# A change to a kernel

A Trainium2 kernel in raw Bass. Each change is traced through the code before it is run; then its result is given, and at the end why.

## The inputs

From the reference program:

~~~python
kernel_name = 'mk_early_fusion_d1_tok_img768_r4_27a20b'
~~~

The reference program's inputs, by name, type and shape:

~~~text
x: float32 [16, 3, 112, 112]
txt: float32 [16, 128, 192]
L0_tok_W: float32 [768, 192]
L0_tok_b: float32 [192]
L0_tok_cls_token: float32 [1, 1, 192]
L0_attn_w_qkv: float32 [576, 192]
L0_attn_b_qkv: float32 [576]
L0_attn_w_out: float32 [192, 192]
L0_attn_b_out: float32 [192]
L0_ffn_router_w: float32 [8, 192]
L0_ffn_probe_w: float32 [24, 192]
L0_ffn_router_emb: float32 [8, 24]
L0_ffn_fatigue: float32 [8]
L0_ffn_energy: float32 [8]
L0_ffn_w_fast1: float32 [8, 192, 768]
L0_ffn_w_slow1: float32 [8, 192, 768]
L0_ffn_h_fast1: float32 [8, 192, 768]
L0_ffn_m_gate1: float32 [8]
L0_ffn_b1: float32 [8, 768]
L0_ffn_w_fast2: float32 [8, 768, 192]
L0_ffn_w_slow2: float32 [8, 768, 192]
L0_ffn_h_fast2: float32 [8, 768, 192]
L0_ffn_m_gate2: float32 [8]
L0_ffn_b2: float32 [8, 192]
~~~

## The kernel

This version passes the check below. Parts that the changes do not touch are left out, as marked.

~~~python
from contextlib import ExitStack
import numpy as np
import concourse.bass as bass
from concourse import mybir
F32 = mybir.dt.float32
F32R = mybir.dt.float32r
I32 = mybir.dt.int32
U32 = mybir.dt.uint32
ALU = mybir.AluOpType
ACT = mybir.ActivationFunctionType
AX = mybir.AxisListType
B = 16
PS = 16
GRID = 7
NPATCH = GRID * GRID
TXT = 128
T = 1 + NPATCH + TXT
HT = T // 2
N = B * T
C = 192
CA, CT = 128, 64
NH, HD = 12, 16
PAIRS = NH // 2
UNITS = 2 * PAIRS
UR = 4
KC = 3 * PS * PS // 128
E, H, TOPK, DR = 8, 768, 2, 24
HC = H // 128
CAP = N + 128
BLOCKS = (TOPK * N + E * 127) // 128
LIST_TILES = -(-N // 128)
SR = 96
SPARE = E * CAP + 8 * 128
ROWS = SPARE + 8 * (SR - T // 2)
HH = H // 2
UPC = H + HH + HC
WCOLS = UPC + HC * C
ROW = C + 2
OW = -(-3 * T // 32) * 32
RC = 2 * E + DR
SCALE = HD ** -0.5
NTOK = B * GRID
NBUF = 3
HP = 96
K_ID, K_TRI = 0, 128
K_ONE = K_TRI + HT
K_DESC = K_ONE + 128
K_BASE = K_DESC + 4 * E
K_TOK = K_BASE + 4 * E
K_JJ = K_TOK + 4
K_KK = K_JJ + BLOCKS
K_CUM = K_KK + LIST_TILES
K_REAL = K_CUM + E * E
K_SPARE = K_REAL + 1
K_COLS = K_SPARE + 8
def shape_constants():
# ... lines 57 to 60 left out
    c[:, K_DESC:K_DESC + 4 * E] = np.tile(E - np.arange(E), 4)
    c[:, K_BASE:K_BASE + 4 * E] = np.tile(CAP * np.arange(E), 4)
# ... lines 63 to 76 left out
def build_program(nc, x, txt, tok_w, tok_b, cls, w_qkv, b_qkv, w_out, b_out, router_w, probe_w, router_emb,
# ... lines 78 to 80 left out
    with ctx:
        def sb(name, shape, dt=F32):
            return ctx.enter_context(nc.sbuf_tensor(name, shape, dt))
        def pb(name, shape, dt=F32):
            return ctx.enter_context(nc.psum_tensor(name, shape, dt))
        def sem(name):
            return ctx.enter_context(nc.semaphore(name))
        def sems(name, n):
            return [sem(f"{name}{i}") for i in range(n)]
        h_dram = nc.dram_tensor("h_tokens", [N + 8, C], F32, kind="Internal").ap()
        emb_dram = nc.dram_tensor("patch_rows", [B * GRID, GRID, C], F32, kind="Internal").ap()
        slots_dram = nc.dram_tensor("slots", [ROWS, ROW], F32, kind="Internal").ap()
# ... lines 93 to 96 left out
        stage_s = sb("stage_s", [128, WCOLS])
# ... lines 98 to 136 left out
        rt = sb("rt", [HT, 4, RC])
# ... lines 138 to 185 left out
        def p_route(): return pV[0:HT, 384:384 + 2 * RC]
        def p_project(i): return pX[:, i * T:(i + 1) * T] if i < 2 else pR[:, T:2 * T]
        def p_rank(): return pV[0:HT, 464:464 + 4 * E]
# ... lines 189 to 193 left out
        slow_up_in, slow_down_in, hebb_in = (sem(n) for n in ("slow_up_in", "slow_down_in", "hebb_in"))
        fast_in = sems("fast_in", 2)
        v_pre, a_pre, t_pre, g_pre = sem("v_pre"), sem("a_pre"), sem("t_pre"), sem("g_pre")
# ... lines 197 to 206 left out
        x2T_ps, x2T_ok, rt_ps, rt_cp, rt_sq, rt_ss, rt_pow = (sem(n) for n in (
            "x2T_ps", "x2T_ok", "rt_ps", "rt_cp", "rt_sq", "rt_ss", "rt_pow"))
# ... lines 209 to 213 left out
        (dl_ok, ed_ok, rank_ps, row_ok, col_ok, pick_sum, sc_done, up_prep, down_prep) = (sem(n) for n in (
            "dl_ok", "ed_ok", "rank_ps", "row_ok", "col_ok", "pick_sum", "sc_done", "up_prep", "down_prep"))
# ... lines 216 to 220 left out
        FIRST, LAST = -2, B + 5
        WARM_FILL, WARM_DRAIN = 22, 14
        QK_DMAS = 9
        def settle(eng):
            eng.sem_inc(settled, 1)
        def run_steps(step):
            for s in range(FIRST, LAST + 1):
                step(s)
        def batch(s, off):
            b = s - off
            return b if 0 <= b < B else None
        def on(b):
            return b is not None
        def n(b, back=0):
            return b + 1 - back
        def un(b, u, back=0):
            return UNITS // UR * (b - back) + u // UR + 1
        def turns(b, k):
            return b // k + 1
        def weight_turn(s):
            return (s - 3) // 2 if s % 2 and 3 <= s < 3 + 2 * E else None
        def pair_of(s):
            return s // 2 - 2 if s % 2 == 0 and 6 <= s < 6 + B else None
        def expert_loads(dst, wA, wB, e):
            ee = slice(e, e + 1)
            A = wA[ee].rearrange("a k h -> (a k) h")
            tail = A[CA:C, :].rearrange("c (x n) -> x c n", x=2)
            return ((dst[:, 0:H], A[0:CA, :]), (dst[:, H:H + HH], tail),
                    (dst[:, UPC:].rearrange("p (k c) -> p k c", k=HC), wB[ee].rearrange("a (k p) c -> p (a k) c", p=128)))
        def expert(e):
            return experts[:, e, :]
        scratch = experts[:].rearrange("p e w -> p (e w)")
        XP = 3 * PS * PS * GRID
        S_SMALL = WCOLS
        S_EMB = S_SMALL + 720
        S_TOKW = S_EMB + GRID * C + C
        S_PT = S_TOKW + KC * C
        S_XP = S_PT + KC * NTOK * 2
# ... lines 259 to 279 left out
        PRE_LO = (2, 4)
        PRE_X = PRE_LO[1] + 2
        PRE_SS = PRE_X + 2
        PRE_EMBN = PRE_SS + 5
        PRE_NT = PRE_EMBN + 1
        PRE_V = PRE_NT + 4
        PRE_STAGE, PRE_T, PRE_G = 11, 5, 3
        def patch_views(c):
            src = xp3[:, c * PS * PS * GRID:(c + 1) * PS * PS * GRID].rearrange("p (i w j) -> p w i j", i=PS, w=GRID)
            return src, xq3.rearrange("p (w c i j) -> p w c i j", w=GRID, c=3, i=PS)[:, :, c]
        block = ctx.enter_context(nc.Block())
        @block.sync
        def _(sp):
# ... lines 293 to 312 left out
            sp.dma_start(slots_dram[E * CAP:SPARE, :].rearrange("(k p) c -> p k c", p=128),
                         empty[:].unsqueeze(1).to_broadcast([128, 8, ROW])).then_inc(s_dummy, 16)
            sp.dma_start(out[N:N + 128, :], empty[:, 0:C]).then_inc(s_dummy, 16)
            sp.wait_ge(emb_ok, GRID)
            hdp = hd3[:, 1:1 + NPATCH, :].rearrange("b (h w) c -> b h w c", h=GRID)
            sp.dma_start(emb_dram, emb).then_inc(s_emb_st, 16)
            sp.wait_ge(s_emb_st, 16)
            sp.dma_start(hd3[:, 1:1 + NPATCH, :], emb_dram.rearrange("(b h) w c -> b (h w) c", h=GRID)).then_inc(s_hd, 16)
            sp.wait_ge(s_hd, 64)
            def load_rows(dst, b, done):
                for a in range(2):
                    sp.dma_start(dst[:, a, :], h_dram[b * T + a * HT:b * T + a * HT + HP, :]).then_inc(done, 16)
            def load_hA(b):
                if b >= 2:
                    sp.wait_ge(xn_ok, n(b, 2))
                load_rows(hA[b % 2], b, hA_in[b % 2])
            def load_fast(e):
                for dst, src in expert_loads(expert(e), w_fast1, w_fast2, e):
                    sp.dma_start(dst, src).then_inc(fast_in[e % 2], 16)
            def load_slow(e, parts, done):
                for dst, src in expert_loads(stage_s, w_slow1, w_slow2, e)[parts]:
                    sp.dma_start(dst, src).then_inc(done, 16)
            def spread_heads(f):
                q, k = qpack[f % NBUF], kdiag[f % NBUF]
                done = qk_in[f % NBUF]
                for tile, ready, q_parts, k_parts in ((qk_hi, qk_hi_ok, (0, 2), (0, 1)), (qk_lo, qk_lo_ok, (1,), (2,))):
                    sp.wait_ge(ready, 3 * n(f))
                    for g in q_parts:
                        sp.dma_start(q[32 * g:32 * g + 32].rearrange("x (w c) t -> x w (c t)", w=2).bitcast(F32),
                                     tile[0:64].rearrange("x c t -> x (c t)").bitcast(F32)).then_inc(done, 16)
                    for g in k_parts:
                        for a in range(2):
                            sp.dma_start(k[32 * g + 16 * a:32 * g + 16 * a + 16, :, a, :].rearrange(
                                "x (w c) t -> x w c t", w=2).bitcast(F32),
                                tile[64 + 32 * a:96 + 32 * a].bitcast(F32)).then_inc(done, 16)
            def step(s):
                a2, f, g, r1 = (batch(s, o) for o in (-2, 0, 1, 3))
# ... lines 350 to 354 left out
                        settle(sp)
                        sp.wait_ge(h2_out[r1 % 2], 32 * (r1 // 2))
                    load_rows(hR[r1 % 2], r1, hR_in[r1 % 2])
                if s == 3:
                    sp.wait_ge(a_pre, PRE_STAGE)
                    sp.wait_ge(t_pre, PRE_T)
                    sp.wait_ge(v_pre, PRE_V)
                    sp.wait_ge(g_pre, PRE_G)
                if on(f):
                    if f >= NBUF:
                        sp.wait_ge(st_ps[(UNITS - 1) % UR], un(f - NBUF, UNITS - 1))
# ... lines 366 to 376 left out
                    for r0, r9 in ((0, 80), (80, HT)):
                        sp.dma_start(out[r1 * T:r1 * T + T, :].rearrange("(a p) c -> p a c", a=2)[r0:r9],
                                     hR[r1 % 2][r0:r9]).then_inc(h2_out[r1 % 2], 16)
                e = weight_turn(s + 2)
                if on(e):
                    if e > 1:
                        sp.wait_ge(hebb_in, 48 * (e - 1))
                    load_fast(e)
                e = weight_turn(s - 1)
                if on(e):
                    if e:
                        sp.wait_ge(up_prep, e)
                    load_slow(e, slice(0, 2), slow_up_in)
                    if e:
                        sp.wait_ge(down_prep, e)
                    load_slow(e, slice(2, 3), slow_down_in)
            run_steps(step)
            sp.wait_ge(tab_ok, 1)
# ... lines 395 to 399 left out
            def load_tile(j, r, guard):
                row = sp.value_load(tabi[0:1, bass.ds(j, 1)], min_val=0, max_val=SPARE - 128)
                if guard:
                    sp.wait_ge(idx_ok, j - 3)
                    sp.wait_ge(sx_ps, j - 3)
                sp.dma_start(xs[r][:], slots_dram[bass.ds(row, 128), :]).then_inc(xs_in[r], 16)
# ... lines 406 to 413 left out
        def _(pe):
            mm = nc.tensor.matmul
            tr = nc.tensor.transpose
            def keep_warm(k, bank=pX):
                for _ in range(k):
                    mm(bank[:, 0:128], ident, ident, start=True, stop=True)
            pe.wait_ge(s_kon, 16)
            pe.wait_ge(a_pre, 3)
            for g in range(3):
                tr(pS[0][:, g * 128:(g + 1) * 128], wqk_in[:, g, 0:128], ident)
                last = tr(pS[1][:, g * 128:(g + 1) * 128], wqk_in[:, g, 128:256], ident)
            last.then_inc(t_pre, 1)
            for g in range(2):
                tr(pT[0][:, g * 96:(g + 1) * 96], wv_in[:, g, 0:128], ident[0:96, 0:96])
# ... lines 428 to 435 left out
            def transpose_patches(w):
                banks = pS if w % 2 == 0 else (pQ, pR)
                if w > 1:
                    pe.wait_ge(patch_ta, w - 1)
                    pe.wait_ge(patch_tv, w - 1)
                for k in range(KC):
                    c0 = (w * KC + k) * 128
                    last = tr(banks[k // 3][:, (k % 3) * NTOK:(k % 3 + 1) * NTOK], xq3[:, c0:c0 + 128], ident[0:NTOK, 0:NTOK])
                last.then_inc(patch_tr, 1)
# ... lines 445 to 466 left out
            def step(s):
                pr, f, g, bk, r1, r0 = (batch(s, o) for o in (-1, 0, 1, 2, 3, 4))
                k = pair_of(s)
                def scores(u):
                    p, a = u // 2, u % 2
                    if u == 0:
                        pe.wait_ge(qk_in[g % NBUF], 16 * QK_DMAS * turns(g, NBUF))
                    if u >= 2:
                        pe.wait_ge(mx_ok[(u - 2) % UR], un(g, u - 2))
                    elif g:
                        pe.wait_ge(mT_ok, n(g, 1))
                        pe.wait_ge(mx_ok[(UNITS - 1) % UR], un(g, UNITS - 1, 1))
                    mm(pS[u % 2][0:HT, 0:2 * T], qpack[g % NBUF][0:96, p, a * HT:(a + 1) * HT], kdiag[g % NBUF][0:96, p, :, :],
                       start=True, stop=True).then_inc(s_ps[u % UR], 1)
# ... lines 481 to 493 left out
                def values(u):
                    p, a = u // 2, u % 2
                    pe.wait_ge(ex_ok[u % UR], un(bk, u))
                    if u == 0:
                        pe.wait_ge(va_ok, n(bk))
                        if bk == 0:
                            pe.wait_ge(a_pre, PRE_STAGE)
                        else:
                            pe.wait_ge(o_cp, 2 * bk)
                    for hh in range(2):
                        h = 2 * p + hh
                        gg, j = h // 4, h % 4
                        dst = (pQ[:, gg * T:(gg + 1) * T] if gg < 2 else pR[:, 0:T])[32 * j:32 * j + 32]
                        last = mm(dst, vaug[bk % NBUF][:, a, h, :], probs[:, u % UR, hh, :], start=(a == 0), stop=(a == 1))
                    last.then_inc(pv_ok[u % UR], 1)
                def project(i):
                    if i == 0:
                        pe.wait_ge(xT_lo, n(f))
                    if i == 2 and on(r1):
                        pe.wait_ge(o_cp, 2 * n(r1))
                    w = slice(i * 128, (i + 1) * 128)
                    o = p_project(i)
                    mm(o, wqkv_hi[:, w], xa_hi[:], start=True, stop=False)
                    mm(o, wqkv_lo[:, w], xa_hi[:], start=False, stop=False)
                    mm(o, wqkv_hi[:, w], xa_lo[:], start=False, stop=False)
                    mm(o, wqkv_t1[:, w], xt[:], start=False, stop=False)
                    mm(o, wqkv_t2[:, w], xt[:], start=False, stop=True).then_inc(qk_ps, 1)
                def project_v(a_):
                    if a_ == 0:
                        pe.wait_ge(qk_lo_ok, 3 * f + 2)
                        if f == 0:
                            pe.wait_ge(v_pre, PRE_V)
                    t = slice(a_ * HT, (a_ + 1) * HT)
                    o = pX[0:HT, a_ * C:(a_ + 1) * C]
                    mm(o, xa_hi[:, t], wqkv_hi[:, 2 * C:], start=True, stop=False)
                    mm(o, xa_hi[:, t], wqkv_lo[:, 2 * C:], start=False, stop=False)
                    mm(o, xa_lo[:, t], wqkv_hi[:, 2 * C:], start=False, stop=False)
                    mm(o, xt[:, t], wqkv_t1[:, 2 * C:], start=False, stop=False)
                    last = mm(o, xt[:, t], wqkv_t2[:, 2 * C:], start=False, stop=True)
                    if a_ == 1:
                        last.then_inc(v_ps, 1)
                def transpose_rows(bank, src):
                    for a_ in range(2):
                        tr(bank[:, a_ * HT:(a_ + 1) * HT], src[:, a_, 0:CA], ident[0:HT, 0:HT])
                        last = tr(bank[0:CT, T + a_ * HT:T + (a_ + 1) * HT], src[:, a_, CA:C], ident[0:HT, 0:HT])
                    return last
                SCORES = ((0, 1), (2,), (3, 4), (5,), (6, 7), (8,), (9, 10), (11,), (), (), (), ())
                if s == 2:
                    keep_warm(WARM_FILL, pT[0])
                for u in range(UNITS):
# ... lines 544 to 554 left out
                        values(u - 1)
                    if u < 3 and on(f):
                        project(u)
                    if u == 4 and on(r0):
                        pe.wait_ge(xn2_ok, n(r0))
                        if s >= 7:
                            pe.wait_ge(rank_ok, (s - 1) // 2 - 2)
                        transpose_rows(pV, xn2[:, r0 % 4]).then_inc(x2T_ps, 1)
                    if u in (5, 6) and on(f):
                        project_v(u - 5)
                    if u == 6 and on(r0):
                        pe.wait_ge(x2T_ok, n(r0))
                        for a_ in range(2):
                            dst = p_route()[:, a_ * RC:(a_ + 1) * RC]
                            mm(dst, xn2T[:, 0, a_ * HT:(a_ + 1) * HT], wroute[:, 0, :], start=True, stop=False)
                            last = mm(dst, xn2T[:, 1, a_ * HT:(a_ + 1) * HT], wroute[:, 1, :], start=False, stop=True)
                        last.then_inc(rt_ps, 1)
                    if u == 8 and on(g):
                        pe.wait_ge(mx_ok[(UNITS - 1) % UR], un(g, UNITS - 1))
                        pe.wait_ge(mx_ok[(UNITS - 2) % UR], un(g, UNITS - 2))
                        tr(pS[0][0:2 * NH, 0:HT], mx[:].rearrange("p h k a -> p (h k a)"), ident[0:HT, 0:HT]).then_inc(mT_ps, 1)
                    if u == 8 and on(r1):
                        pe.wait_ge(o_ok, n(r1))
                        if on(r0):
                            pe.wait_ge(rt_cp, n(r0))
                        for a_ in range(2):
                            for gg in range(3):
# ... lines 582 to 591 left out
                    if u == 10 and on(k):
# ... lines 593 to 595 left out
                        if on(r0):
                            pe.wait_ge(rt_cp, n(r0))
                        mm(p_rank(), kon[0:HT, K_TRI:K_TRI + HT], hot[:, 0, :, :], start=True, stop=False)
                        mm(p_rank(), kon[0:HT, K_TRI:K_TRI + HT], hot[:, 1, :, :], start=False, stop=False)
# ... lines 600 to 608 left out
            U = [pS, pT]
            def transpose_slots(j, r, t, guard):
                pe.wait_ge(xs_in[r], 16 * t + 16)
                if guard:
                    pe.wait_ge(sx_ok, 3 * j)
                tr(pX[:, 0:128], xs[r][:, 0:CA], ident)
                tr(pX[0:CT, 128:256], xs[r][:, CA:C], ident).then_inc(sx_ps, 1)
# ... lines 616 to 631 left out
            def down(j, par, guard, ew):
                if guard:
                    pe.wait_ge(ys_ok, j)
                for k in range(HC):
                    if k % 3 == 0:
                        pe.wait_ge(hid_ok, 2 * j + 1 + k // 3)
                    c0 = UPC + k * C
                    last = mm(pV[:, 0:C], hid[par][:, k * 128:(k + 1) * 128],
                              experts[:, bass.ds(ew, 1), c0:c0 + C].rearrange("p a w -> p (a w)"),
                              start=(k == 0), stop=(k == HC - 1))
                last.then_inc(y2_ps, 1)
            def expert_of(j):
                return pe.value_load(tabi[0:1, bass.ds(BLOCKS + j, 1)], min_val=0, max_val=E - 1)
# ... lines 645 to 650 left out
            def ffn(t, r, guard, ahead=2):
                j, par = 4 * t + r, r % 2
                e = expert_of(j)
                if ahead:
                    up(j + 1, 1 - par, guard)
                if ahead > 1:
                    transpose_slots(j + 2, (r + 2) % 4, t + (r + 2) // 4, True)
                down(j, par, guard, e)
# ... lines 659 to 666 left out
        def _(act):
# ... lines 668 to 705 left out
            def step(s):
                pr, f, g, bk, r0 = (batch(s, o) for o in (-1, 0, 1, 2, 4))
                k = pair_of(s)
                def slot_channels(c):
                    if c == 0 and k > 1:
                        act.wait_ge(sc_done, 128 * (k - 1))
                    i = (2 * k - 2) % 4
                    sc.copy(slot_rows[0:HT, :, c, 0:C], xn2[:, i:i + 2].rearrange("p b a c -> p (b a) c")).then_inc(slot_cp, 1)
                for u in range(UNITS):
                    if on(bk):
# ... lines 716 to 732 left out
                    if u in (2, 3) and on(f):
                        act.wait_ge(qk_ps, 3 * f + (2 if u == 2 else 3))
                        if f and u == 2:
                            act.wait_ge(qk_in[(f - 1) % NBUF], 16 * QK_DMAS * turns(f - 1, NBUF))
                        for i in ((0, 1) if u == 2 else (2,)):
                            sc.activation(qk_hi[:, i, :], p_project(i), ACT.Identity,
                                          bias=bqk[:, i:i + 1]).then_inc(qk_hi_ok, 1)
                    if u == 5 and on(r0):
                        act.wait_ge(x2T_ps, n(r0))
                        if r0:
                            act.wait_ge(rt_ps, n(r0, 1))
                        sc.copy(xn2T[:, 0, :], pV[:, 0:T])
                        sc.copy(xn2T[0:CT, 1, :], pV[0:CT, T:2 * T]).then_inc(x2T_ok, 1)
                    if u == 4 and on(k):
                        slot_channels(0)
                    if u == 6 and on(pr):
                        act.wait_ge(ln1_pow, n(pr))
                        if pr:
                            act.wait_ge(xT_ps, n(pr, 1))
                        rs = rs1[pr % 2]
                        for a in range(2):
                            last = sc.activation(xn[:, a, :], hA[pr % 2][0:HT, a, :], ACT.Identity,
                                                 bias=rs[:, a, 2:3], scale=rs[:, a, 1:2])
                        last.then_inc(xn_ok, 1)
                    if u == 7 and on(r0):
                        act.wait_ge(rt_ps, n(r0))
                        if r0 >= 2:
                            act.wait_ge(lin_ok, r0 // 2)
                        sl = slice(2 * (r0 % 2), 2 * (r0 % 2) + 2)
                        sc.copy(rt[:, sl, :], p_route().rearrange("p (a r) -> p a r", a=2)).then_inc(rt_cp, 1)
                    if u == 7 and on(f):
                        act.wait_ge(v_ps, n(f))
                        sc.copy(vaug[f % NBUF].rearrange("p a h d -> p (a h) d")[:, :, 0:HD],
# ... lines 766 to 769 left out
                    if u == 8 and on(g):
                        act.wait_ge(mT_ps, n(g))
                        if g:
                            act.wait_ge(m_in[(g - 1) % NBUF], 32 * turns(g - 1, NBUF))
                        sc.mul(mT[:], pS[0][0:2 * NH, 0:HT], -1.0).then_inc(mT_ok, 1)
                    if u == 8 and on(k):
                        slot_channels(1)
                    if u == 9 and on(pr):
# ... lines 778 to 782 left out
                        sc.copy(xa_hi[:], pX[:, 0:T])
                        sc.copy(xt[0:CT, :], pX[0:CT, T:2 * T]).then_inc(xT_hi, 1)
                    if u == 10 and on(bk):
                        act.wait_ge(pv_ok[7 % UR], un(bk, 7))
                        if bk:
                            act.wait_ge(o_tr_ok, n(bk, 1))
                        sc.copy(o_raw[:, 0:2 * T], pQ[:, 0:2 * T]).then_inc(o_cp, 1)
                if on(bk):
                    act.wait_ge(pv_ok[(UNITS - 1) % UR], un(bk, UNITS - 1))
                    sc.copy(o_raw[:, 2 * T:3 * T], pR[:, 0:T]).then_inc(o_cp, 1)
            act.wait_ge(v_pre, PRE_V)
            run_steps(step)
            def tile(j, par, guard):
                act.wait_ge(sx_ps, j + 1)
                if guard:
                    act.wait_ge(u_ps, j - 1)
                sc.copy(sxa[par], pX[:, 0:128]).then_inc(sx_ok, 1)
                for x_ in range(2):
                    sc.copy(sxt[par][CT * x_:CT * x_ + CT, :], pX[0:CT, 128:256]).then_inc(sx_ok, 1)
            def relu_tile(j, par, guard):
                act.wait_ge(u_ps, j + 1)
                act.wait_ge(w1_ok, j + 1)
                if guard:
                    act.wait_ge(hid_ok, 2 * (j - 1))
                for k in range(HC):
                    ins = sc.activation(relu[par][:, k * 128:(k + 1) * 128],
                                        (pS if k < 3 else pT)[par][:, (k % 3) * 128:(k % 3 + 1) * 128],
                                        ACT.Relu, bias=up_w[par][:, H + HH + k:H + HH + k + 1])
                    if k % 3 == 2:
                        ins.then_inc(relu_ok, 1)
# ... lines 813 to 816 left out
            def ffn(t, r, guard, ahead=2):
                j, par = 4 * t + r, r % 2
                if ahead > 1:
                    tile(j + 2, par, True)
                if ahead:
                    relu_tile(j + 1, 1 - par, guard)
# ... lines 823 to 830 left out
        def _(dve):
            v = nc.vector
            pre = [0]
            def p(ins):
                pre[0] += 1
                ins.then_inc(v_pre, 1)
                return pre[0]
            def pw(ins):
                dve.wait_ge(v_pre, p(ins))
# ... lines 840 to 909 left out
            def norm_stats(src, st, st_sem, b, a):
                ins = v.bn_stats(st[b % 2][:, a, :], src[0:HT, a, :])
                if a == 1:
                    ins.then_inc(st_sem, 1)
            def norm_aggregate(st, mv, st_sem, mv_sem, b):
                dve.wait_ge(st_sem, n(b))
                settle(dve)
                v.bn_aggr(mv[b % 2][:, 0, :], st[b % 2][:, 0, :])
                v.bn_aggr(mv[b % 2][:, 1, :], st[b % 2][:, 1, :]).then_inc(mv_sem, 1)
            def step(s):
# ... lines 920 to 922 left out
                def expert_part(i, e):
                    rows, cols = ((slice(0, 128), slice(0, H)), (slice(0, 128), slice(H, H + HH)), (slice(0, 128), slice(UPC, WCOLS)))[i]
                    gate = mg[rows, i // 2, e:e + 1]
                    ins = v.scalar_tensor_tensor(expert(e)[rows, cols], stage_s[rows, cols], gate, expert(e)[rows, cols], ALU.mult, ALU.add)
                    if i == 0:
                        v.tensor_copy(expert(e)[:, H + HH:UPC], b1_cols[:, e, :])
                    if i:
                        ins.then_inc(up_prep if i == 1 else down_prep, 1)
                def route(i, k):
# ... lines 932 to 948 left out
                    if i in (5, 11):
                        dve.wait_ge(lg_ok if i == 5 else lg2_ok, k)
                        v.tensor_reduce(top[:, c, :], src[:], AX.X, ALU.max).then_inc(pick_max[c], 1)
                    if i in (6, 12):
                        dve.wait_ge(pick_max[c], k)
                        v.tensor_tensor(cand[:], src[:], top[:, c, :].unsqueeze(2).to_broadcast([HT, 4, E]), ALU.is_equal).then_inc(pick_eq[c], 1)
                    if i in (7, 13):
                        dve.wait_ge(pick_eq[c], k)
# ... lines 957 to 970 left out
                def maximum(u):
                    pp, a = u // 2, u % 2
                    dve.wait_ge(s_ps[u % UR], un(g, u))
                    if u == 0 and g:
                        dve.wait_ge(mT_ps, n(g, 1))
                    v.tensor_reduce(mx[:, :, pp, a], pS[u % 2][0:HT, 0:2 * T].rearrange("p (h t) -> p h t", h=2),
                                    AX.X, ALU.max).then_inc(mx_ok[u % UR], 1)
                def low_part(i):
                    dve.wait_ge(qk_hi_ok, 3 * f + (2 if i < 2 else 3))
                    if i == 0 and f:
                        dve.wait_ge(qk_in[(f - 1) % NBUF], 16 * QK_DMAS * turns(f - 1, NBUF))
                    v.scalar_tensor_tensor(qk_lo[:, i, :], p_project(i), bqk[:, i:i + 1],
                                           qk_hi[:, i, :].bitcast(F32), ALU.add, ALU.subtract).then_inc(qk_lo_ok, 1)
                MAXIMA = ((0, 1), (2,), (3, 4), (5,), (6, 7), (8,), (9, 10), (11,), (), (), (), ())
                FIRST_HALF = ((), (), (), (), (), (), (), (), (), (), (0, 1, 2), (3, 4, 5, 6, 7))
                SECOND_HALF = ((), (8, 9), (10, 11), (12,), (13, 14), (15, 16), (), (), (), (), (), ())
                PARTS = {8: 0, 10: 1}
                o_blocks = o_tr.rearrange("p (b x) -> p b x", x=32)
                for u in range(UNITS):
                    if on(g):
# ... lines 991 to 1015 left out
                            dve.wait_ge(y_ps, n(r1, 1))
                            settle(dve)
                        v.transpose(o_out, o_tr).then_inc(o_ok, 1)
                    if u == 8 and on(r0):
                        sl = slice(2 * (r0 % 2), 2 * (r0 % 2) + 2)
                        dve.wait_ge(rt_cp, n(r0))
                        v.tensor_tensor(rsq[:, sl, :], rt[:, sl, 2 * E:], rt[:, sl, 2 * E:], ALU.mult).then_inc(rt_sq, 1)
                        dve.wait_ge(rt_sq, n(r0))
                        if r0 >= 2:
                            dve.wait_ge(rt_pow, n(r0, 2))
                        v.tensor_reduce(rss[:, sl], rsq[:, sl, :], AX.X, ALU.add).then_inc(rt_ss, 1)
                    if u == 8 and on(p2):
                        dve.wait_ge(hA_in[p2 % 2], 32 * turns(p2, 2))
                        if p2 >= 2:
                            dve.wait_ge(ln1_pow, n(p2, 2))
                        norm_stats(hA[p2 % 2], st1, ln1_st, p2, 0)
                        norm_stats(hA[p2 % 2], st1, ln1_st, p2, 1)
                    if u == 9 and on(r1):
                        dve.wait_ge(y_ps, n(r1))
                        dve.wait_ge(hR_in[r1 % 2], 32 * turns(r1, 2))
                        h2 = hR[r1 % 2][0:HT].rearrange("p a c -> p (a c)")
                        v.tensor_tensor(h2, pV[0:HT, 0:2 * C], h2, ALU.add).then_inc(h2_ok, 1)
                        dve.wait_ge(h2_ok, n(r1))
                        norm_stats(hR[r1 % 2], st2, ln2_st, r1, 0)
                        norm_stats(hR[r1 % 2], st2, ln2_st, r1, 1)
                    if u == 9 and on(p2):
                        norm_aggregate(st1, mv1, ln1_st, ln1_mv, p2)
                    if u == 10 and on(r1):
                        norm_aggregate(st2, mv2, ln2_st, ln2_mv, r1)
                    if on(pair_of(s + 1)):
                        for i in FIRST_HALF[u]:
                            route(i, pair_of(s + 1))
                    if on(k):
                        for i in SECOND_HALF[u]:
                            route(i, k)
                        if u == 9:
                            dve.wait_ge(ed_ok, k)
                            v.tensor_scalar(rinv[:], edl[:], 1.0, None, ALU.add).then_inc(den_ok, 1)
                        if u == 10:
                            dve.wait_ge(den_ok, k)
# ... lines 1056 to 1058 left out
                        if u == 11:
                            dve.wait_ge(gate0_ok, k)
                            v.tensor_tensor(gates[:, 1, :], gates[:, 0, :], edl[:], ALU.mult).then_inc(gate1_ok, 1)
                    e = weight_turn(s - 2)
                    if on(e):
                        if u == 8:
                            dve.wait_ge(hebb_in, 48 * e + 48)
                            dve.wait_ge(slow_up_in, 32 * e + 32)
                            if e == 0:
                                dve.wait_ge(s_sm, 16 * small_loads)
                        if u in PARTS:
                            expert_part(PARTS[u], e)
                    e = weight_turn(s - 3)
                    if on(e) and u == 8:
                        dve.wait_ge(slow_down_in, 16 * e + 16)
                        expert_part(2, e)
                if on(k):
# ... lines 1076 to 1090 left out
            def link(ins):
                links[0] += 1
                ins.then_inc(tch, 1)
                dve.wait_ge(tch, links[0])
# ... lines 1095 to 1114 left out
            def square(j, par, guard):
                for i in range(2):
                    dve.wait_ge(relu_ok, 2 * j + 1 + i)
                    if guard and i == 0:
                        dve.wait_ge(y2_ps, j - 1)
                    r_ = relu[par][:, i * HH:(i + 1) * HH]
                    v.tensor_tensor(hid[par][:, i * HH:(i + 1) * HH], r_, r_, ALU.mult).then_inc(hid_ok, 1)
            def stage_up(j, par):
                e = dve.value_load(tabi[0:1, bass.ds(BLOCKS + j, 1)], min_val=0, max_val=E - 1)
                v.tensor_copy(up_w[par][:].unsqueeze(1), experts[:, bass.ds(e, 1), 0:UPC]).then_inc(w1_ok, 1)
            def output(j, r, par, guard, e):
                dve.wait_ge(y2_ps, j + 1)
                v.tensor_tensor(ysum[par], pV[:, 0:C], b2_bc[:, bass.ds(e, 1), :].rearrange("p a c -> p (a c)"),
                                ALU.add).then_inc(ys_ok, 1)
                dve.wait_ge(ys_ok, j + 1)
                if guard:
                    dve.wait_ge(add_done, 16 * (j - 1))
                v.tensor_scalar(ygate[par], ysum[par], gate_row[r][:, 0:1], None, ALU.mult).then_inc(yg_ok, 1)
            def keep_gate_row(j, r, t, guard):
                dve.wait_ge(xs_in[r], 16 * t + 16)
                if guard:
                    dve.wait_ge(add_done, 16 * (j - 3))
                v.tensor_copy(gate_row[r][:, 0:1], xs[r][:, C:C + 1])
                v.tensor_copy(gate_row[r][:, 1:2].bitcast(U32), xs[r][:, C + 1:C + 2].bitcast(U32)).then_inc(idx_ok, 1)
            def ffn(t, r, guard, guard_row, ahead=2):
                j, par = 4 * t + r, r % 2
                if ahead > 1:
                    stage_up(j + 2, par)
                if ahead:
                    square(j + 1, 1 - par, guard)
                if ahead > 1:
                    keep_gate_row(j + 2, (r + 2) % 4, t + (r + 2) // 4, guard_row)
                e = dve.value_load(tabi[0:1, bass.ds(BLOCKS + j, 1)], min_val=0, max_val=E - 1)
                output(j, r, par, guard, e)
# ... lines 1149 to 1161 left out
        def _(pool):
            g = nc.gpsimd
            g.memset(wo_in, 0.0).then_inc(g_pre, 1)
            pool.wait_ge(g_pre, 1)
            for eh in range(2):
                pool.dma_start(wo_in[:, eh, :].rearrange("p (h d) -> p h d", d=32)[:, :, 0:HD],
# ... lines 1168 to 1173 left out
            g.memset(powers[:, 0:2], -0.5)
            g.memset(powers[:, 2:4], 0.5).then_inc(g_pre, 1)
            pool.wait_ge(g_pre, 2)
            pool.wait_ge(v_pre, PRE_SS)
            g.tensor_tensor(r_sc[:, 1:2], r_sc[:, 0:1], powers[0:E, 2:3], ALU.pow).then_inc(g_pre, 1)
            def rsqrt(mv, rs, mv_sem, pe_sem, pow_sem, b):
                pool.wait_ge(mv_sem, n(b))
                settle(pool)
                r = rs[b % 2]
                g.tensor_scalar(r[:, :, 2:3], mv[b % 2][:, :, 0:1], -1.0, None, ALU.mult)
                g.tensor_scalar(r[:, :, 0:1], mv[b % 2][:, :, 1:2], 1e-5, None, ALU.add).then_inc(pe_sem, 1)
                pool.wait_ge(pe_sem, 2 * b + 1)
                g.tensor_tensor(r[:, :, 1], r[:, :, 0], powers[:, 0:2], ALU.pow).then_inc(pe_sem, 1)
                pool.wait_ge(pe_sem, 2 * b + 2)
                g.tensor_tensor(r[:, :, 2], r[:, :, 2], r[:, :, 1], ALU.mult).then_inc(pow_sem, 1)
            def scatter(j):
                a, c = j // 2, j % 2
                settle(pool)
                g.indirect_dma_start(slots_dram, bass.IndirectOffsetOnAxis(ap=rowi[:, c, a:a + 1], axis=0),
                                     slot_rows[:, a, c, :], None).then_inc(sc_done, 16)
            def step(s):
                p2, r1, r0 = (batch(s, o) for o in (-2, 3, 4))
# ... lines 1196 to 1199 left out
                    pool.wait_ge(row_ok, k)
                    for j in range(5 if on(r0) else 8):
                        scatter(j)
                e = weight_turn(s - 1)
                if on(e):
                    pool.wait_ge(fast_in[e % 2], 48 * turns(e, 2))
                    settle(pool)
                    for dst, src in expert_loads(expert(e), h_fast1, h_fast2, e):
                        pool.dma_start(dst, src, accum_op=ALU.add).then_inc(hebb_in, 16)
                k = pair_of(s)
                if on(k):
                    pool.wait_ge(hot_ok[0], k)
# ... lines 1212 to 1223 left out
                if on(r0):
# ... lines 1225 to 1227 left out
                    sl = slice(2 * (r0 % 2), 2 * (r0 % 2) + 2)
                    nc.gpsimd.tensor_tensor(rnm[:, sl], rss[:, sl], powers[:, 2:4], ALU.pow).then_inc(rt_pow, 1)
                if on(pair_of(s - 1)) and on(r0):
                    for j in range(5, 8):
# ... lines 1232 to 1249 left out
                    last.then_inc(col_ok, 1)
                    pool.wait_ge(col_ok, k)
                    nc.gpsimd.tensor_scalar(tokf[:], tokf[:], float(2 * T), None, ALU.add)
            pool.wait_ge(g_pre, 2)
            for i in range(NBUF):
                pool.dma_start(kdiag[i][96:98], head_select).then_inc(s_zero, 16)
            pool.wait_ge(v_pre, PRE_V)
            pool.wait_ge(s_dummy, 16 * 2)
            pool.wait_ge(s_zero, 16 * NBUF)
            run_steps(step)
# ... lines 1260 to 1262 left out
            def add(j, r, guard):
                pool.wait_ge(yg_ok, j + 1)
                pool.wait_ge(idx_ok, j + 1)
                if guard:
                    pool.wait_ge(add_done, 16 * j)
                settle(pool)
                g.indirect_dma_start(out, bass.IndirectOffsetOnAxis(ap=gate_row[r][:, 1:2].bitcast(U32), axis=0),
                                     ygate[r % 2], None, compute_op=ALU.add).then_inc(add_done, 16)
            for r in range(4):
                add(r, r, r > 0)
# ... lines 1273 to 1276 left out
_INS = ["x", "txt", "L0_tok_W", "L0_tok_b", "L0_tok_cls_token", "L0_attn_w_qkv", "L0_attn_b_qkv", "L0_attn_w_out",
# ... lines 1278 to 1280 left out
def kernel(**inputs):
    import concourse.bacc as bacc
    from concourse.bass_utils import run_bass_kernel_spmd
    nc = bacc.Bacc("TRN2", target_bir_lowering=False, num_devices=1)
    arrays = {f"in_{k}": np.ascontiguousarray(inputs[k]) for k in _INS}
    arrays.update({f"const_{k}": a for k, a in shape_constants().items()})
    args = [nc.dram_tensor(k, a.shape, mybir.dt.from_np(a.dtype), kind="ExternalInput").ap() for k, a in arrays.items()]
    out = nc.dram_tensor("out_rows", [N + 128, C], F32, kind="ExternalOutput").ap()
    build_program(nc, *args, out)
    r = run_bass_kernel_spmd(nc, [arrays], core_ids=[0])
    return r.results[0]["out_rows"][:N].reshape(B, T, C)
~~~

## The check

Each version is built for the chip and then run in the instruction-level simulator with its race detector on. The run must end, and the outputs must be finite and agree with the reference within bounds. A version can fail by a data race, a semaphore race, a deadlock, NaN or inf, wrong values, a read of memory that it has not written, or a refusal by the build. The simulator fills memory that was never written with NaN and refuses most reads of bytes that still belong to an earlier tile. The race detector takes semaphore waits and drains, with what follows from them, as order. Queue order serves between TensorE's matmuls and transposes, except in the row-tile case below; on another engine it does not order a compute instruction's write after an earlier compute instruction's read, whatever the distance. It also counts as data races, when nothing orders them, two engines on one PSUM bank and 32-partition quadrant, reads included; two matmuls from different row tiles of one tiling mode into one bank and quadrant; and two Pool instructions in which different Q7 cores both read or both write the same 16 partitions, the cores being counted from each operand's start partition. A wait on an engine's compute instruction covers its earlier compute instructions. Most reads of SBUF or PSUM bytes last written under another tensor's name are refused, padding included.

## Change 1, to the kernel above

~~~diff
--- before.py
+++ after.py
@@ -237,8 +237,10 @@
             return UNITS // UR * (b - back) + u // UR + 1
         def turns(b, k):
             return b // k + 1
-        def weight_turn(s):
-            return (s - 3) // 2 if s % 2 and 3 <= s < 3 + 2 * E else None
+        def weight_turn(s, off):
+            e, r = divmod(s - off, 3)
+            return e if r == 0 and 0 < e < E else None
+        FAST, HEBB, UP, DOWN = -5, -3, -1, 0
         def pair_of(s):
             return s // 2 - 2 if s % 2 == 0 and 6 <= s < 6 + B else None
         def expert_loads(dst, wA, wB, e):
@@ -313,6 +315,16 @@
             sp.dma_start(slots_dram[E * CAP:SPARE, :].rearrange("(k p) c -> p k c", p=128),
                          empty[:].unsqueeze(1).to_broadcast([128, 8, ROW])).then_inc(s_dummy, 16)
             sp.dma_start(out[N:N + 128, :], empty[:, 0:C]).then_inc(s_dummy, 16)
+            def load_fast(e):
+                for dst, src in expert_loads(expert(e), w_fast1, w_fast2, e):
+                    sp.dma_start(dst, src).then_inc(fast_in[e % 2], 16)
+            def load_slow(e, parts, done):
+                for dst, src in expert_loads(stage_s, w_slow1, w_slow2, e)[parts]:
+                    sp.dma_start(dst, src).then_inc(done, 16)
+            load_fast(0)
+            sp.wait_ge(t_pre, 3)
+            load_slow(0, slice(0, 2), slow_up_in)
+            load_slow(0, slice(2, 3), slow_down_in)
             sp.wait_ge(emb_ok, GRID)
             hdp = hd3[:, 1:1 + NPATCH, :].rearrange("b (h w) c -> b h w c", h=GRID)
             sp.dma_start(emb_dram, emb).then_inc(s_emb_st, 16)
@@ -326,12 +338,6 @@
                 if b >= 2:
                     sp.wait_ge(xn_ok, n(b, 2))
                 load_rows(hA[b % 2], b, hA_in[b % 2])
-            def load_fast(e):
-                for dst, src in expert_loads(expert(e), w_fast1, w_fast2, e):
-                    sp.dma_start(dst, src).then_inc(fast_in[e % 2], 16)
-            def load_slow(e, parts, done):
-                for dst, src in expert_loads(stage_s, w_slow1, w_slow2, e)[parts]:
-                    sp.dma_start(dst, src).then_inc(done, 16)
             def spread_heads(f):
                 q, k = qpack[f % NBUF], kdiag[f % NBUF]
                 done = qk_in[f % NBUF]
@@ -355,11 +361,6 @@
                         settle(sp)
                         sp.wait_ge(h2_out[r1 % 2], 32 * (r1 // 2))
                     load_rows(hR[r1 % 2], r1, hR_in[r1 % 2])
-                if s == 3:
-                    sp.wait_ge(a_pre, PRE_STAGE)
-                    sp.wait_ge(t_pre, PRE_T)
-                    sp.wait_ge(v_pre, PRE_V)
-                    sp.wait_ge(g_pre, PRE_G)
                 if on(f):
                     if f >= NBUF:
                         sp.wait_ge(st_ps[(UNITS - 1) % UR], un(f - NBUF, UNITS - 1))
@@ -377,18 +378,21 @@
                     for r0, r9 in ((0, 80), (80, HT)):
                         sp.dma_start(out[r1 * T:r1 * T + T, :].rearrange("(a p) c -> p a c", a=2)[r0:r9],
                                      hR[r1 % 2][r0:r9]).then_inc(h2_out[r1 % 2], 16)
-                e = weight_turn(s + 2)
+                if s == -1:
+                    sp.wait_ge(a_pre, PRE_STAGE)
+                    sp.wait_ge(t_pre, PRE_T)
+                    sp.wait_ge(v_pre, PRE_V)
+                    sp.wait_ge(g_pre, PRE_G)
+                    load_fast(1)
+                e = weight_turn(s, FAST)
+                if on(e) and e > 1:
+                    sp.wait_ge(hebb_in, 48 * (e - 1))
+                    load_fast(e)
+                e = weight_turn(s, HEBB)
                 if on(e):
-                    if e > 1:
-                        sp.wait_ge(hebb_in, 48 * (e - 1))
-                    load_fast(e)
-                e = weight_turn(s - 1)
-                if on(e):
-                    if e:
-                        sp.wait_ge(up_prep, e)
+                    sp.wait_ge(up_prep, e)
                     load_slow(e, slice(0, 2), slow_up_in)
-                    if e:
-                        sp.wait_ge(down_prep, e)
+                    sp.wait_ge(down_prep, e)
                     load_slow(e, slice(2, 3), slow_down_in)
             run_steps(step)
             sp.wait_ge(tab_ok, 1)
@@ -555,14 +559,14 @@
                         values(u - 1)
                     if u < 3 and on(f):
                         project(u)
-                    if u == 4 and on(r0):
+                    if u == 3 and on(r0):
                         pe.wait_ge(xn2_ok, n(r0))
                         if s >= 7:
                             pe.wait_ge(rank_ok, (s - 1) // 2 - 2)
                         transpose_rows(pV, xn2[:, r0 % 4]).then_inc(x2T_ps, 1)
                     if u in (5, 6) and on(f):
                         project_v(u - 5)
-                    if u == 6 and on(r0):
+                    if u == 5 and on(r0):
                         pe.wait_ge(x2T_ok, n(r0))
                         for a_ in range(2):
                             dst = p_route()[:, a_ * RC:(a_ + 1) * RC]
@@ -573,7 +577,7 @@
                         pe.wait_ge(mx_ok[(UNITS - 1) % UR], un(g, UNITS - 1))
                         pe.wait_ge(mx_ok[(UNITS - 2) % UR], un(g, UNITS - 2))
                         tr(pS[0][0:2 * NH, 0:HT], mx[:].rearrange("p h k a -> p (h k a)"), ident[0:HT, 0:HT]).then_inc(mT_ps, 1)
-                    if u == 8 and on(r1):
+                    if u == 7 and on(r1):
                         pe.wait_ge(o_ok, n(r1))
                         if on(r0):
                             pe.wait_ge(rt_cp, n(r0))
@@ -737,14 +741,20 @@
                         for i in ((0, 1) if u == 2 else (2,)):
                             sc.activation(qk_hi[:, i, :], p_project(i), ACT.Identity,
                                           bias=bqk[:, i:i + 1]).then_inc(qk_hi_ok, 1)
-                    if u == 5 and on(r0):
+                    if u == 4 and on(r0):
                         act.wait_ge(x2T_ps, n(r0))
                         if r0:
                             act.wait_ge(rt_ps, n(r0, 1))
                         sc.copy(xn2T[:, 0, :], pV[:, 0:T])
                         sc.copy(xn2T[0:CT, 1, :], pV[0:CT, T:2 * T]).then_inc(x2T_ok, 1)
-                    if u == 4 and on(k):
+                    if u == 5 and on(k):
                         slot_channels(0)
+                    if u == 6 and on(r0):
+                        act.wait_ge(rt_ps, n(r0))
+                        if r0 >= 2:
+                            act.wait_ge(lin_ok, r0 // 2)
+                        sl = slice(2 * (r0 % 2), 2 * (r0 % 2) + 2)
+                        sc.copy(rt[:, sl, :], p_route().rearrange("p (a r) -> p a r", a=2)).then_inc(rt_cp, 1)
                     if u == 6 and on(pr):
                         act.wait_ge(ln1_pow, n(pr))
                         if pr:
@@ -754,12 +764,6 @@
                             last = sc.activation(xn[:, a, :], hA[pr % 2][0:HT, a, :], ACT.Identity,
                                                  bias=rs[:, a, 2:3], scale=rs[:, a, 1:2])
                         last.then_inc(xn_ok, 1)
-                    if u == 7 and on(r0):
-                        act.wait_ge(rt_ps, n(r0))
-                        if r0 >= 2:
-                            act.wait_ge(lin_ok, r0 // 2)
-                        sl = slice(2 * (r0 % 2), 2 * (r0 % 2) + 2)
-                        sc.copy(rt[:, sl, :], p_route().rearrange("p (a r) -> p a r", a=2)).then_inc(rt_cp, 1)
                     if u == 7 and on(f):
                         act.wait_ge(v_ps, n(f))
                         sc.copy(vaug[f % NBUF].rearrange("p a h d -> p (a h) d")[:, :, 0:HD],
@@ -982,9 +986,10 @@
                     v.scalar_tensor_tensor(qk_lo[:, i, :], p_project(i), bqk[:, i:i + 1],
                                            qk_hi[:, i, :].bitcast(F32), ALU.add, ALU.subtract).then_inc(qk_lo_ok, 1)
                 MAXIMA = ((0, 1), (2,), (3, 4), (5,), (6, 7), (8,), (9, 10), (11,), (), (), (), ())
-                FIRST_HALF = ((), (), (), (), (), (), (), (), (), (), (0, 1, 2), (3, 4, 5, 6, 7))
+                FIRST_HALF = ((), (), (), (), (), (), (), (), (), (0, 1), (2, 3, 4), (5, 6, 7))
                 SECOND_HALF = ((), (8, 9), (10, 11), (12,), (13, 14), (15, 16), (), (), (), (), (), ())
-                PARTS = {8: 0, 10: 1}
+                UP_AT = 9
+                PARTS = {UP_AT: 0, 10: 1}
                 o_blocks = o_tr.rearrange("p (b x) -> p b x", x=32)
                 for u in range(UNITS):
                     if on(g):
@@ -1016,7 +1021,7 @@
                             dve.wait_ge(y_ps, n(r1, 1))
                             settle(dve)
                         v.transpose(o_out, o_tr).then_inc(o_ok, 1)
-                    if u == 8 and on(r0):
+                    if u == 7 and on(r0):
                         sl = slice(2 * (r0 % 2), 2 * (r0 % 2) + 2)
                         dve.wait_ge(rt_cp, n(r0))
                         v.tensor_tensor(rsq[:, sl, :], rt[:, sl, 2 * E:], rt[:, sl, 2 * E:], ALU.mult).then_inc(rt_sq, 1)
@@ -1030,7 +1035,7 @@
                             dve.wait_ge(ln1_pow, n(p2, 2))
                         norm_stats(hA[p2 % 2], st1, ln1_st, p2, 0)
                         norm_stats(hA[p2 % 2], st1, ln1_st, p2, 1)
-                    if u == 9 and on(r1):
+                    if u == 8 and on(r1):
                         dve.wait_ge(y_ps, n(r1))
                         dve.wait_ge(hR_in[r1 % 2], 32 * turns(r1, 2))
                         h2 = hR[r1 % 2][0:HT].rearrange("p a c -> p (a c)")
@@ -1040,7 +1045,7 @@
                         norm_stats(hR[r1 % 2], st2, ln2_st, r1, 1)
                     if u == 9 and on(p2):
                         norm_aggregate(st1, mv1, ln1_st, ln1_mv, p2)
-                    if u == 10 and on(r1):
+                    if u == 9 and on(r1):
                         norm_aggregate(st2, mv2, ln2_st, ln2_mv, r1)
                     if on(pair_of(s + 1)):
                         for i in FIRST_HALF[u]:
@@ -1059,17 +1064,17 @@
                         if u == 11:
                             dve.wait_ge(gate0_ok, k)
                             v.tensor_tensor(gates[:, 1, :], gates[:, 0, :], edl[:], ALU.mult).then_inc(gate1_ok, 1)
-                    e = weight_turn(s - 2)
+                    e = 0 if s == UP else weight_turn(s, UP)
                     if on(e):
-                        if u == 8:
+                        if u == UP_AT:
                             dve.wait_ge(hebb_in, 48 * e + 48)
                             dve.wait_ge(slow_up_in, 32 * e + 32)
                             if e == 0:
                                 dve.wait_ge(s_sm, 16 * small_loads)
                         if u in PARTS:
                             expert_part(PARTS[u], e)
-                    e = weight_turn(s - 3)
-                    if on(e) and u == 8:
+                    e = 0 if s == DOWN else weight_turn(s, DOWN)
+                    if on(e) and u == UP_AT:
                         dve.wait_ge(slow_down_in, 16 * e + 16)
                         expert_part(2, e)
                 if on(k):
@@ -1186,6 +1191,13 @@
                 g.tensor_tensor(r[:, :, 1], r[:, :, 0], powers[:, 0:2], ALU.pow).then_inc(pe_sem, 1)
                 pool.wait_ge(pe_sem, 2 * b + 2)
                 g.tensor_tensor(r[:, :, 2], r[:, :, 2], r[:, :, 1], ALU.mult).then_inc(pow_sem, 1)
+            def load_hebb(e):
+                if e:
+                    pool.wait_ge(up_prep, e)
+                pool.wait_ge(fast_in[e % 2], 48 * turns(e, 2))
+                settle(pool)
+                for dst, src in expert_loads(expert(e), h_fast1, h_fast2, e):
+                    pool.dma_start(dst, src, accum_op=ALU.add).then_inc(hebb_in, 16)
             def scatter(j):
                 a, c = j // 2, j % 2
                 settle(pool)
@@ -1200,12 +1212,9 @@
                     pool.wait_ge(row_ok, k)
                     for j in range(5 if on(r0) else 8):
                         scatter(j)
-                e = weight_turn(s - 1)
-                if on(e):
-                    pool.wait_ge(fast_in[e % 2], 48 * turns(e, 2))
-                    settle(pool)
-                    for dst, src in expert_loads(expert(e), h_fast1, h_fast2, e):
-                        pool.dma_start(dst, src, accum_op=ALU.add).then_inc(hebb_in, 16)
+                e = weight_turn(s, HEBB)
+                if on(e) and s % 2 == 0 and s:
+                    load_hebb(e)
                 k = pair_of(s)
                 if on(k):
                     pool.wait_ge(hot_ok[0], k)
@@ -1250,9 +1259,12 @@
                     last.then_inc(col_ok, 1)
                     pool.wait_ge(col_ok, k)
                     nc.gpsimd.tensor_scalar(tokf[:], tokf[:], float(2 * T), None, ALU.add)
+                if on(e) and (s % 2 or not s):
+                    load_hebb(e)
             pool.wait_ge(g_pre, 2)
             for i in range(NBUF):
                 pool.dma_start(kdiag[i][96:98], head_select).then_inc(s_zero, 16)
+            load_hebb(0)
             pool.wait_ge(v_pre, PRE_V)
             pool.wait_ge(s_dummy, 16 * 2)
             pool.wait_ge(s_zero, 16 * NBUF)
~~~

### Trace

1. Hunks, in order.
- `weight_turn(s, off)` now gives one expert every three steps, for e = 1..7, with FAST -5, HEBB -3, UP -1, DOWN 0.
- SP preamble: `load_fast(0)` writes `expert(0)`. After `t_pre` 3 both `load_slow(0)` parts write `stage_s`. Semaphores `fast_in[0]`, `slow_up_in`, `slow_down_in`.
- The SP waits on `a_pre`, `t_pre`, `v_pre` and `g_pre` move from s=3 to s=-1, with `load_fast(1)` behind them. Later loads use the new turns.
- PE: row transposes into pV u4→u3, routing u6→u5, the o/y block u8→u7.
- ACT: x2T copy u5→u4, `slot_channels(0)` u4→u5, rt copy u7→u6.
- DVE: FIRST_HALF one place earlier, UP_AT = 9, rsq u8→u7, h2 u9→u8, the st2 aggregate u10→u9, new expert turns.
- Pool: `load_hebb` with an `up_prep` wait. `load_hebb(0)` goes before the steps, the rest early in even steps or late in odd steps and step 0.

2. The schedule with numbers. FAST for e is s=3e-5: e=2 at 1, e=7 at 16. HEBB is 3e-3: e=1 at 0, e=2 at 3, e=7 at 18. UP is 3e-1: e=0 at -1, e=1 at 2, e=7 at 20. DOWN is 3e: e=0 at 0, e=7 at 21. LAST = B + 5 = 21, so the last turn falls inside `run_steps`. `0 < e < E` excludes e=0, which DVE adds by `0 if s == UP` and SP and Pool cover before their steps. e=1 at FAST (s=-2) is dropped by `e > 1` and loaded at s=-1. All eight experts get each stage once.

3. Can `hebb_in` be met by other increments? Pool issues expert e only after `up_prep` ≥ e. DVE raises `up_prep` to e in part 1 of expert e-1, behind `hebb_in` ≥ 48(e-1)+48 = 48e. So the first 48e have landed before the next three DMAs start. SP waits 48(e-1): 48 at s=1, 288 at s=16, each a complete set. This closes by `pool.wait_ge(up_prep, e)`.

4. `fast_in`. Expert 2 reuses `fast_in[0]` at s=1, after `hebb_in` ≥ 48. Hebb 0 was issued behind `fast_in[0]` ≥ 48, so the old set is complete and consumed. Expert 3 at s=4 waits 96, which covers Hebb 1 and its wait of 48 on `fast_in[1]`. The accumulate DMA also starts after the plain DMA's full count, as the Trainium skill's DMA page requires for an accumulate beside another access. Closed.

5. `stage_s` reuse. `load_slow(e)` at s=3e-3 waits `up_prep` ≥ e (DVE s=3e-4, u=10) and `down_prep` ≥ e (DVE s=3e-3, u=9). Part 0 precedes part 1 on DVE, so the wait on part 1 covers it. `slow_up_in` 32e+32 and `slow_down_in` 16e+16 are both consumed before the next loads. At s=0 SP waits for DVE u=9, which needs `slow_down_in` 16 from the preamble. SP's own hA load for the step is issued earlier. No cycle.

6. Is `expert(0)` free in the preamble? `scratch` is the flat view of `experts`, and the first offset is `S_SMALL = WCOLS`. The scratch offsets begin exactly at expert 1, so expert 0's columns 0..2309 are outside them. The old code already loaded expert 0 at s=1, before its s=3 waits. Closed as far as printed.

7. Is `stage_s` free at `t_pre` 3? Its users in the preamble and the views `wqk_in`, `wv_in`, `wo_in` are defined in left-out lines. The PE transposes of `wqk_in` carry `t_pre` 1, those of `wv_in` follow. A third increment for `wo_in` would fit, with 4 and 5 for later work. Whether ACT reads the stage up to `PRE_STAGE` cannot be shown. This stays a risk, not a finding.

8. `load_fast(1)` at s=-1. Expert 1 overlays flat columns 2310..4619; S_SMALL takes 720 and S_EMB 1344+192 = 1536, together 2256, so the emb rows lie here. The emb DMA is waited by `s_emb_st` 16. The compute readers are covered by `a_pre`, `t_pre`, `v_pre` and `g_pre` final counts. `empty` is read by the `s_dummy` DMAs, which SP does not wait for; its place is left out. Are the counts reachable at s=-1? Pool reaches `g_pre` 3 before its steps, and ACT waits `PRE_V` before its own, so preamble work does not hang on SP's steps.

9. Pool order before the steps: `load_hebb(0)` needs `fast_in[0]` 48, issued by SP before any new wait. SP's `t_pre` 3 needs PE's early transposes; `wo_in` is memset and loaded earlier on Pool than `load_hebb(0)`. DVE at s=-1, u=9 needs `hebb_in` 48, `slow_up_in` 32 and `s_sm`; the first two are met. The small loads' issuer is left out.

10. Pool inside the steps. At s=6 `load_hebb(3)` waits `up_prep` 3, from DVE s=5, u=10, which needs `hebb_in` 144? Correction: UP at s=5 is e=2, which waits 48·2+48 = 144, issued by Pool late in s=3. Met. At s=9 e=4 waits `up_prep` 4, from DVE s=8. At s=0 the late branch takes e=1 and needs DVE s=-1. No wait points forward.

11. pV on PE. Transposes fill columns 0..355, routes 384..463, ranks 464..495, y 0..383. At u=3 PE waits `xn2_ok`, downstream of the previous step's h2, and `rank_ok`. ACT copies at u=4 behind `x2T_ps`; PE routes at u=5 behind `x2T_ok`; ACT copies rt at u=6 behind `rt_ps`; PE writes y at u=7 behind `rt_cp`; DVE reads at u=8 behind `y_ps`. Each handover of the bank keeps its semaphore, so no collision.

12. Do the earlier waits form a cycle? PE at u=7 waits `o_ok`. The DVE transpose stands before the u=7 rsq and u=8 h2 blocks in the loop body. MAXIMA is empty from u=8, and maximum 11 at u=7 needs scores 11, which SCORES places at u=7; the left-out PE lines presumably issue it above the y block. DVE rsq at u=7 needs ACT u=6, which needs PE u=5. PE at u=3 waits `xn2_ok`; its producer is in left-out lines. Were it behind maxima 6 and 7 of u=4 there would be a cycle, but nothing printed puts it there.

13. DVE moves. At u=8 st1 statistics precede h2; at u=9 the st1 aggregate precedes the st2 aggregate, each behind its `st_sem`. mv2 of batch b is rewritten after `y_ps(b)`, which follows PE's wait on `xn2_ok(b-1)` and with it Pool's earlier `rsqrt`. Routes 0 and 1 at u=9 come after rsq and rss at u=7; the order of routes is unchanged. The rt slot reuse keeps `lin_ok` ≥ r0//2 on ACT.

14. `slot_channels(0)` keeps its `sc_done` wait and only moves later. Its xn2 reads stay before channel 1 at u=8, and `slot_cp` order is unchanged.

15. The tail. `expert_part(2, 7)` now runs at s=21 rather than 20. The experts' readers pick e out of `tabi`, which DVE completes after its steps, behind the later `link` waits; that covers the s=21 writes. The unloaded-expert case does not arise.

16. Weighing. Every printed semaphore count closes, and no cycle appears. The riskiest new access is the preamble write of `stage_s`, guarded by `sp.wait_ge(t_pre, 3)`; next is the u=3 wait on `xn2_ok`. Neither shows a fault in printed lines. The forecast is a pass, with a race on the stage or scratch as the main alternative.

Verdict before the run: it passes the check (chance of passing: 75 in 100).

### Result

The version passed the check. It also gave the right result on a Trainium2 chip.

## Why change 1 passed

A near version failed with a semaphore race:

~~~text
SemaphoreRace: Pool (I-8549) increments semaphore 120:hebb_in from 144 to 160 and is not ordered after DVE (I-6514)'s wait for it >= 144, which can be met by Pool (I-8505) (incremented it to 112), Pool (I-8506) (incremented it to 128), Pool (I-8507) (incremented it to 144) and also by Pool (I-8506) (incremented it to 128), Pool (I-8507) (incremented it to 144) and this update: on hardware the wait may pass after either.
~~~

From that version to this one:

~~~diff
--- before.py
+++ after.py
@@ -1193,4 +1193,6 @@
                 g.tensor_tensor(r[:, :, 2], r[:, :, 2], r[:, :, 1], ALU.mult).then_inc(pow_sem, 1)
             def load_hebb(e):
+                if e:
+                    pool.wait_ge(up_prep, e)
                 pool.wait_ge(fast_in[e % 2], 48 * turns(e, 2))
                 settle(pool)
~~~

In steps, Pool still issues the next expert's accumulate DMAs one step after DVE's wait for the previous expert, as before the change, while that wait moves from u=8 to u=9. All of these DMAs raise the single counter `hebb_in`. `load_hebb` keeps this right with `if e:` / `pool.wait_ge(up_prep, e)`. DVE raises `up_prep` to e in `expert_part(1, e - 1)`, which stands after `dve.wait_ge(hebb_in, 48 * e + 48)` for expert e-1, a value of 48e.

The near version lacks only those two lines. Its message names a DVE wait for 144, which is expert 2's `48 * 2 + 48`. Pool I-8505, I-8506 and I-8507 bring the counter to 112, 128 and 144, so they are expert 2's three DMAs. I-8549, from 144 to 160, is expert 3's first. The wait could be met by I-8506, I-8507 and I-8549 while I-8505's data is still missing. With the lines, expert 3 waits for `up_prep` 3, so DVE's wait for 144 has already passed.

The deciding rule comes from the message and from the Trainium skill's DMA page, whose text says that two DMAs in flight on one semaphore can fill each other's count. The pass shows that the simulator found no race; the correct result on the chip was a separate run.

The trace in hindsight. The forecast was right. Step 3 decided it: it asked whether other increments could meet the `hebb_in` wait and closed it by `pool.wait_ge(up_prep, e)`, the very line whose absence fails the near version. Step 10 gave the case in the message: wait 144 for expert 2 at s=5, and `load_hebb(3)` at s=6.

Step 1 is inexact on `FIRST_HALF`: routes 0, 1, 3 and 4 move one place earlier, while 2, 5, 6 and 7 keep theirs. Step 16 nevertheless ranked the `stage_s` write as riskiest; the near run points at `hebb_in` instead.

Steps 7, 8, 9, 11, 12 and 15 rested partly on left-out lines, step 12 with "presumably". The pass settles, for the simulator, the doubts about `t_pre` 3 guarding the stage, the scratch under expert 1, the bank handovers and the `xn2_ok` wait at u=3.

To carry over. When DMA issues, or the waits on a counter shared by successive groups, are moved, check that each group's first increment is ordered after the wait that counts the previous group, or after the increments which that wait counts, not merely after the issue of their DMAs.
